# Spill semaphores for the shared Q and attention-output buffer: regrouping the completion counts of the DRAM spills and the waits on them

A Trainium2 kernel in raw Bass, reviewed for correctness before it was run.

## The reference

~~~python
import numpy as np
import jax
import jax.numpy as jnp
def _softmax(x, axis=-1):
    return jax.nn.softmax(x, axis=axis)
def _gelu(x):
    return jax.nn.gelu(x, approximate=True)
def _silu(x):
    return jax.nn.silu(x)
def _sigmoid(x):
    return jax.nn.sigmoid(x)
def _layernorm(x, axis=-1, eps=1e-05):
    m = jnp.mean(x, axis=axis, keepdims=True)
    v = jnp.var(x, axis=axis, keepdims=True)
    return (x - m) / jnp.sqrt(v + eps)
def _scatter_add(tgt, idx, src, axis=0):
    return tgt.at[idx].add(src)
def _segment_sum(src, seg, n):
    return jax.ops.segment_sum(src, seg, n)
kernel_name = 'mk_flamingo_gated_d1_seqx_r8_93fcab'
def setup_inputs(seed: int=0):
    np.random.seed(seed)
    _w = jnp.asarray
    def _rec_inputs():
        import jax
        import jax.numpy as jnp
        _rk = jax.random.key(seed)
        x = -0.0003929 + 0.9999 * jax.random.normal(jax.random.fold_in(_rk, 1), (8, 56, 512), jnp.float32)
        _lenS = 56 - jax.random.randint(jax.random.fold_in(_rk, 7), (8,), 0, max(1, 56 // 4) + 1, jnp.int32)
        _lenS2 = 1500 - jax.random.randint(jax.random.fold_in(_rk, 8), (8,), 0, max(1, 1500 // 4) + 1, jnp.int32)
        _ctx_4096P = jax.random.normal(jax.random.fold_in(_rk, 11), (8, 16, 512), jnp.float32)
        _ctx_4096c = jax.random.dirichlet(jax.random.fold_in(_rk, 511), 0.3 * jnp.ones((16,), jnp.float32), (8, 1500))
        _ctx_4096t = jnp.einsum('bsk,bkd->bsd', _ctx_4096c, _ctx_4096P)
        _ctx_4096t = _ctx_4096t * jax.lax.rsqrt(jnp.mean(jnp.square(_ctx_4096t)) + 1e-12) * 0.953939
        ctx_4096 = 2.81802e-05 + 1.00001 * (_ctx_4096t + 0.3 * jax.random.normal(jax.random.fold_in(_rk, 611), (8, 1500, 512), jnp.float32))
        _g = jax.random.normal(jax.random.fold_in(_rk, 9001), (2, 1), jnp.float32)
        _g = jnp.sign(_g) * jnp.maximum(jnp.abs(_g), 1.0) + (_g == 0) * 1.0
        g_xattn = _g[0]
        g_ffn = _g[1]
        return (x, ctx_4096, g_xattn, g_ffn)
    x, ctx_4096, g_xattn, g_ffn = _rec_inputs()
    def _L0_xattn_setup():
        import jax, jax.numpy as jnp
        import numpy as np
        B, S, F = (2, 256, 512)
        HQ, HKV, D = (32, 8, 128)
        REP = HQ // HKV
        key = jax.random.key(seed)
        ks = jax.random.split(key, 6)
        scale = 0.02
        return {'query': jax.random.normal(ks[0], (B, S, F), jnp.float32), 'value': jax.random.normal(ks[1], (B, S, F), jnp.float32), 'wq': jax.random.normal(ks[2], (F, HQ * D), jnp.float32) * scale, 'wk': jax.random.normal(ks[3], (F, HKV * D), jnp.float32) * scale, 'wv': jax.random.normal(ks[4], (F, HKV * D), jnp.float32) * scale, 'wo': jax.random.normal(ks[5], (HQ * D, F), jnp.float32) * scale}
    _L0_xattn_all = _L0_xattn_setup()
    _L0_xattn_in = {k: v for k, v in _L0_xattn_all.items() if k in ('wq', 'wk', 'wv', 'wo')}
    del _L0_xattn_all
    def _L0_ffn_setup():
        import jax, jax.numpy as jnp
        import numpy as np
        LORA_SCALING = 1.0 / 2.0
        def _qlora_linear(x, wq, A, B):
            w = jnp.tile(wq, (1, 4))
            base = x @ w.T
            lora = x @ A.T @ B.T
            return base + lora * LORA_SCALING
        key = jax.random.key(seed)
        ks = jax.random.split(key, 10)
        d, h, r = (512, 1376, 2)
        return {'x': jax.random.normal(ks[0], (16, 1, d), dtype=jnp.float32), 'w1q': jax.random.normal(ks[1], (h, d // 4), dtype=jnp.float32) * 0.02, 'a1': jax.random.normal(ks[2], (r, d), dtype=jnp.float32) * 0.02, 'b1': jax.random.normal(ks[3], (h, r), dtype=jnp.float32) * 0.02, 'w3q': jax.random.normal(ks[4], (h, d // 4), dtype=jnp.float32) * 0.02, 'a3': jax.random.normal(ks[5], (r, d), dtype=jnp.float32) * 0.02, 'b3': jax.random.normal(ks[6], (h, r), dtype=jnp.float32) * 0.02, 'w2q': jax.random.normal(ks[7], (d, h // 4), dtype=jnp.float32) * 0.02, 'a2': jax.random.normal(ks[8], (r, h), dtype=jnp.float32) * 0.02, 'b2': jax.random.normal(ks[9], (d, r), dtype=jnp.float32) * 0.02}
    _L0_ffn_all = _L0_ffn_setup()
    _L0_ffn_in = {k: v for k, v in _L0_ffn_all.items() if k in ('w1q', 'a1', 'b1', 'w3q', 'a3', 'b3', 'w2q', 'a2', 'b2')}
    del _L0_ffn_all
    return {'x': x, 'ctx_4096': ctx_4096, 'g_xattn': g_xattn, 'g_ffn': g_ffn, 'L0_xattn_wq': _L0_xattn_in['wq'], 'L0_xattn_wk': _L0_xattn_in['wk'], 'L0_xattn_wv': _L0_xattn_in['wv'], 'L0_xattn_wo': _L0_xattn_in['wo'], 'L0_ffn_w1q': _L0_ffn_in['w1q'], 'L0_ffn_a1': _L0_ffn_in['a1'], 'L0_ffn_b1': _L0_ffn_in['b1'], 'L0_ffn_w3q': _L0_ffn_in['w3q'], 'L0_ffn_a3': _L0_ffn_in['a3'], 'L0_ffn_b3': _L0_ffn_in['b3'], 'L0_ffn_w2q': _L0_ffn_in['w2q'], 'L0_ffn_a2': _L0_ffn_in['a2'], 'L0_ffn_b2': _L0_ffn_in['b2']}
def reference(x, ctx_4096, g_xattn, g_ffn, L0_xattn_wq, L0_xattn_wk, L0_xattn_wv, L0_xattn_wo, L0_ffn_w1q, L0_ffn_a1, L0_ffn_b1, L0_ffn_w3q, L0_ffn_a3, L0_ffn_b3, L0_ffn_w2q, L0_ffn_a2, L0_ffn_b2):
    import jax
    import jax.numpy as jnp
    def _L0_xattn_ref(query, value, wq, wk, wv, wo):
        import jax, jax.numpy as jnp
        import numpy as np
        B, S, F = (2, 256, 512)
        HQ, HKV, D = (32, 8, 128)
        REP = HQ // HKV
        key = value
        b, tq, _ = query.shape
        tk = key.shape[1]
        q = (query @ wq).reshape(b, tq, HQ, D)
        k = (key @ wk).reshape(b, tk, HKV, D)
        v = (value @ wv).reshape(b, tk, HKV, D)
        k = jnp.repeat(k, REP, axis=2)
        v = jnp.repeat(v, REP, axis=2)
        q = q * (1.0 / jnp.sqrt(jnp.asarray(D, q.dtype)))
        scores = jnp.einsum('bqhd,bkhd->bhqk', q, k)
        probs = jax.nn.softmax(scores, axis=-1)
        out = jnp.einsum('bhqk,bkhd->bqhd', probs, v).reshape(b, tq, HQ * D)
        return out @ wo
    def _L0_ffn_ref(x, w1q, a1, b1, w3q, a3, b3, w2q, a2, b2):
        import jax, jax.numpy as jnp
        import numpy as np
        LORA_SCALING = 1.0 / 2.0
        def _qlora_linear(x, wq, A, B):
            w = jnp.tile(wq, (1, 4))
            base = x @ w.T
            lora = x @ A.T @ B.T
            return base + lora * LORA_SCALING
        gate = jax.nn.silu(_qlora_linear(x, w1q, a1, b1))
        up = _qlora_linear(x, w3q, a3, b3)
        return _qlora_linear(gate * up, w2q, a2, b2)
    x = x + jnp.tanh(g_xattn[0]) * _L0_xattn_ref(_layernorm(x, axis=-1), ctx_4096, L0_xattn_wq, L0_xattn_wk, L0_xattn_wv, L0_xattn_wo)
    x = x + jnp.tanh(g_ffn[0]) * _L0_ffn_ref(_layernorm(x, axis=-1), L0_ffn_w1q, L0_ffn_a1, L0_ffn_b1, L0_ffn_w3q, L0_ffn_a3, L0_ffn_b3, L0_ffn_w2q, L0_ffn_a2, L0_ffn_b2)
    return x
_drawn_inputs = setup_inputs
def setup_inputs(seed=0):
    import zlib
    import numpy as np
    out = dict(_drawn_inputs(seed))
    spreads = {}
    factors = {'L0_xattn_wq': 3.655,
     'L0_xattn_wk': 3.659,
     'L0_ffn_a1': 8.0,
     'L0_ffn_b1': 8.0,
     'L0_ffn_a3': 8.0,
     'L0_ffn_b3': 8.0,
     'L0_ffn_a2': 8.0,
     'L0_ffn_b2': 8.0}
    for name, (base, spread) in spreads.items():
        noise = np.random.default_rng([zlib.crc32(name.encode()), seed]).standard_normal(out[name].shape)
        drawn = base * np.exp(spread * noise) if base else spread * noise
        out[name] = jnp.asarray(drawn.astype(out[name].dtype))
    for name, factor in factors.items():
        out[name] = (out[name] * factor).astype(out[name].dtype)
    return out
~~~

## The kernel before

This version passed the check below.

Parts that the change does not touch are left out, as marked.

~~~python
from contextlib import ExitStack
import concourse.bass as bass
from concourse import mybir
F32 = mybir.dt.float32
F32R = mybir.dt.float32r
ALU = mybir.AluOpType
ACT = mybir.ActivationFunctionType
AX = mybir.AxisListType
B, TQ, F = 8, 56, 512
TK = 1500
HQ, HKV, D = 32, 8, 128
REP = HQ // HKV
HID = 1376
EPS = 1e-5
SCALE = 1.0 / float(D) ** 0.5
LORA = 0.5
NF = F // 128
TOK = B * TQ
TT = 112
NT = TOK // TT
G = 2
PAIRS = HKV // G
GH = HQ // G
QUARTERS = 4
CH = 125
NCH = TK // CH
PCH = (2, 4, 2, 4)
PC0 = tuple(sum(PCH[:q]) for q in range(QUARTERS))
PW = tuple(n * CH for n in PCH)
P0 = tuple(n * CH for n in PC0)
THIRDS = 3
T3 = TK // THIRDS
ROWS = 2 * TQ
CPB = 4
NPT = NCH // CPB
VW = 2 * D
HEADS4 = 4
NG4 = HQ // HEADS4
W4 = NF * HEADS4 * D
HQR = HID // 4
HCUT = [(0, 128), (128, 128), (256, HQR - 256)]
HCH = [(q * HQR + o, n, j) for q in range(4) for j, (o, n) in enumerate(HCUT)]
LN_USES = NF
Q_USES = HQ
V_USES = NCH
BODY = 2 * V_USES + PAIRS * (QUARTERS + 1)
GROUP = QUARTERS + B * BODY - QUARTERS
MAIN0 = LN_USES + Q_USES
END = MAIN0 + G * GROUP
U_V01 = 0
U_K = {1: V_USES, 2: V_USES + 5}
U_O = {0: V_USES + 4, 1: V_USES + 9, 2: V_USES + 10 + 16, 3: V_USES + 10 + 17 + 4}
U_KV = V_USES + 10
U_K0 = V_USES + 10 + 17
LOADS_G = 2 + B * QUARTERS
L_MAIN = NG4
L_WO = L_MAIN + G * LOADS_G
L_FFN = L_WO + NG4
def flamingo_kernel(nc, x, ctx, gx, gf, wq, wk, wv, wo, w1, w3, w2, a13, a2, b13, b2, out, q_dram, o_dram):
    es = ExitStack()
    with es:
        def sb(name, shape, dt=F32):
            return es.enter_context(nc.sbuf_tensor(name, shape, dt))
        def sem(name):
            return es.enter_context(nc.semaphore(name))
        stage = sb("stage", [128, 2, W4])
        wk_hi = sb("wk_hi", [128, W4], F32R)
        wk_lo = sb("wk_lo", [128, W4], F32R)
        wv_hi = sb("wv_hi", [128, W4], F32R)
        wv_lo = sb("wv_lo", [128, W4], F32R)
        cx_hi = sb("cx_hi", [128, NF * TK], F32R)
        cx_lo = sb("cx_lo", [128, NF * TK], F32R)
        v_hi = sb("v_hi", [128, NCH * VW], F32R)
        v_lo = sb("v_lo", [128, NCH * VW], F32R)
        k_hi = sb("k_hi", [128, TK], F32R)
        k_lo = sb("k_lo", [128, TK], F32R)
        qo = sb("qo", [128, GH * TOK])
        qs_hi = sb("qs_hi", [128, GH * TQ], F32R)
        qs_lo = sb("qs_lo", [128, GH * TQ], F32R)
        p_sb = sb("p_sb", [128, 2 * TK])
        pt = sb("pt", [128, NPT * CPB * 4 * ROWS], F32R)
        otmp = sb("otmp", [128, 2 * ROWS])
        ident = sb("ident", [128, 128])
        negmax = sb("negmax", [128, 2])
        psum_row = sb("psum_row", [128, 2])
        rinv = sb("rinv", [128, 2])
        stats = sb("stats", [128, NT, 6])
        mv = sb("mv", [128, NT, 2])
        std = sb("std", [128, NT])
        rstd = sb("rstd", [128, NT])
        gates = sb("gates", [128, 2])
        tgate = sb("tgate", [128, 2])
        a13_raw = sb("a13_raw", [128, NF, 4])
        a13_hi = sb("a13_hi", [128, NF, 4], F32R)
        a13_lo = sb("a13_lo", [128, NF, 4], F32R)
        a2_sb = sb("a2_sb", [128, len(HCH), 2])
        banks = es.enter_context(nc.psum_tensor("banks", [128, 8, 512], F32))
        ring = [banks[:, 6, :], banks[:, 7, :]]
        def w4(t):
            return t[:, :].rearrange("p (f n) -> p f n", f=NF)
        wkh, wkl, wvh, wvl = w4(wk_hi), w4(wk_lo), w4(wv_hi), w4(wv_lo)
        def part(t, q):
            return t[:, NF * P0[q]:NF * (P0[q] + PW[q])]
        cxh = [part(cx_hi, q).rearrange("p (f t) -> p f t", f=NF) for q in range(QUARTERS)]
        cxl = [part(cx_lo, q).rearrange("p (f t) -> p f t", f=NF) for q in range(QUARTERS)]
        vh = v_hi[:, :].rearrange("p (c n) -> p c n", c=NCH)
        vl = v_lo[:, :].rearrange("p (c n) -> p c n", c=NCH)
        qo3 = qo[:, :].rearrange("p (h t) -> p h t", h=GH)
        qsh3 = qs_hi[:, :].rearrange("p (h t) -> p h t", h=GH)
        qsl3 = qs_lo[:, :].rearrange("p (h t) -> p h t", h=GH)
        ph = p_sb[:, :].rearrange("p (h t) -> p h t", h=2)
        pt6 = pt[:, :].rearrange("p (g c s h r) -> p g c s h r", g=NPT, c=CPB, s=2, h=2)
        pt3 = pt[:, :].rearrange("p (c n) -> p c n", c=NCH)
        blk_hi = [cx_hi[:, s * W4:(s + 1) * W4].rearrange("p (f n) -> p f n", f=NF) for s in range(2)]
        blk_lo = [cx_lo[:, s * W4:(s + 1) * W4].rearrange("p (f n) -> p f n", f=NF) for s in range(2)]
        x_t = p_sb[0:TT, 0:NT * F].rearrange("p (t n) -> p t n", t=NT)
        XNW = F + 128
        xn_t = qo[0:TT, 0:NT * XNW].rearrange("p (t n) -> p t n", t=NT)
        xT = pt[:, 0:10 * TOK].rearrange("p (s f t) -> p s f t", s=2, f=NF + 1)
        ot_hi = [wk_hi[:, 0:HEADS4 * TOK], wv_hi[:, 0:HEADS4 * TOK]]
        ot_lo = [wk_lo[:, 0:HEADS4 * TOK], wv_lo[:, 0:HEADS4 * TOK]]
        w1h, w1l = cx_hi[:, 2 * W4:2 * W4 + HID], cx_lo[:, 2 * W4:2 * W4 + HID]
        w3h, w3l = v_hi[:, 0:HID], v_lo[:, 0:HID]
        w2h = v_hi[:, HID:HID + 3 * F].rearrange("p (j n) -> p j n", j=3)
        w2l = v_lo[:, HID:HID + 3 * F].rearrange("p (j n) -> p j n", j=3)
        o0 = NT * XNW
        b13_sb = qo[0:4, o0:o0 + 2 * HID].rearrange("p (s n) -> p s n", s=2)
        o0 += 2 * HID
        b2_sb = qo[0:2, o0:o0 + F]
        o0 += F
        t13 = qo[0:4, o0:o0 + TOK]
        o0 += TOK
        t2 = qo[0:2, o0:o0 + TOK]
        flat = stage[:, :, :].rearrange("p s n -> p (s n)")
        act_t = [flat[:, i * TOK:(i + 1) * TOK] for i in range(2)]
        asum = flat[:, 2 * TOK:5 * TOK].rearrange("p (j t) -> p j t", j=3)
        sig_t = [p_sb[:, NT * F + i * TOK:NT * F + (i + 1) * TOK] for i in range(2)]
        ash = k_hi[:, 0:3 * TOK].rearrange("p (j t) -> p j t", j=3)
        asl = k_lo[:, 0:3 * TOK].rearrange("p (j t) -> p j t", j=3)
        x_loaded = sem("x_loaded")
        small_loaded = sem("small_loaded")
        ident_zeroed = sem("ident_zeroed")
        ident_ready = sem("ident_ready")
        staged = [sem("staged0"), sem("staged1")]
        split_hi = sem("split_hi")
        split_done = sem("split_done")
        ln_step = sem("ln_step")
        var_ready = sem("var_ready")
        std_ready = sem("std_ready")
        xn_ready = sem("xn_ready")
        use_full = sem("use_full")
        use_hi = sem("use_hi")
        use_done = sem("use_done")
        q_spilled = [sem(f"q_spilled{j}") for j in range(4)]
        q_loaded = sem("q_loaded")
        qs_hi_ready = sem("qs_hi_ready")
        qs_ready = sem("qs_ready")
        score_full = sem("score_full")
        max_ready = sem("max_ready")
        exp_ready = sem("exp_ready")
        recip_ready = sem("recip_ready")
        prob_ready = sem("prob_ready")
        tr_full = sem("tr_full")
        tr_hi = sem("tr_hi")
        tr_done = sem("tr_done")
        o_spilled = sem("o_spilled")
        o_loaded = [sem(f"o_loaded{j}") for j in range(4)]
        ot_hi_ready = sem("ot_hi_ready")
        ot_ready = sem("ot_ready")
        blk_used = sem("blk_used")
        y_full = sem("y_full")
        gate_ready = sem("gate_ready")
        x1_ready = sem("x1_ready")
        bz_zeroed = sem("bz_zeroed")
        b_loaded = sem("b_loaded")
        a_hi = sem("a_hi")
        a_ready = sem("a_ready")
        t13_full = sem("t13_full")
        t13_ready = sem("t13_ready")
        h_full = sem("h_full")
        h_exp = sem("h_exp")
        ffn_step = sem("ffn_step")
        act_ready = sem("act_ready")
        t2_full = sem("t2_full")
        t2_ready = sem("t2_ready")
        as_hi = sem("as_hi")
        as_ready = sem("as_ready")
        y2_full = sem("y2_full")
        out_ready = sem("out_ready")
        out_stored = sem("out_stored")
        block = es.enter_context(nc.Block())
        def first_use(g, b):
            return MAIN0 + g * GROUP + QUARTERS + b * BODY
        @block.sync
        def _(sp):
            def load(slot, width, src):
                sp.dma_start(stage[:, slot, 0:width], src).then_inc(staged[slot], 16)
            sp.dma_start(x_t, x.rearrange("(t p) n -> p t n", p=TT)).then_inc(x_loaded, 16)
            load(0, W4, wq[0])
            load(1, W4, wq[1])
            sp.dma_start(gates[:, 0:1], gx.partition_broadcast(128)).then_inc(small_loaded, 16)
            sp.dma_start(gates[:, 1:2], gf.partition_broadcast(128)).then_inc(small_loaded, 16)
            sp.dma_start(a13_raw[:, :, :], a13).then_inc(small_loaded, 16)
            sp.dma_start(a2_sb[:, :, :], a2).then_inc(small_loaded, 16)
            def spill_q(k):
                sp.wait_ge(use_done, LN_USES + HEADS4 * (k + 1))
                sp.dma_start(q_dram[k // 4][:, (k % 4) * HEADS4 * TOK:(k % 4 + 1) * HEADS4 * TOK],
                             qo[:, (k % 4) * HEADS4 * TOK:(k % 4 + 1) * HEADS4 * TOK]).then_inc(q_spilled[k % 4], 16)
            for k in range(2, NG4):
                sp.wait_ge(split_done, k - 1)
                load(k % 2, W4, wq[k])
                spill_q(k - 2)
            spill_q(NG4 - 2)
            spill_q(NG4 - 1)
            with sp.Fori(0, G) as g:
                n0 = g * LOADS_G + L_MAIN
                sp.wait_ge(split_done, n0 - 1)
                load(0, W4, wk[g])
                sp.wait_ge(split_done, n0)
                load(1, W4, wv[g])
                for q in range(QUARTERS):
                    sp.wait_ge(split_done, n0 + 1 + q)
                    load(q % 2, NF * PW[q], part(ctx[0], q))
                sp.wait_ge(o_spilled, g * 16)
                for j in range(4):
                    sp.wait_ge(q_spilled[j], 2 * 16)
                sp.dma_start(qo[:, :], q_dram[g]).then_inc(q_loaded, 16)
                with sp.Fori(1, B) as b:
                    for q in range(QUARTERS):
                        sp.wait_ge(split_done, g * LOADS_G + b * QUARTERS + (L_MAIN + 1 + q))
                        load(q % 2, NF * PW[q], part(ctx[b], q))
                sp.wait_ge(use_done, (g + 1) * GROUP + MAIN0)
                sp.dma_start(o_dram[g], qo[:, :]).then_inc(o_spilled, 16)
            for k in range(NG4):
                n = L_WO + k
                sp.wait_ge(split_done, n - 1)
                load(n % 2, W4, wo[(k + 4) % NG4])
                if k == 2:
                    sp.wait_ge(o_spilled, G * 16)
                if 2 <= k < 6:
                    sp.wait_ge(ot_ready, k - 1)
                    c = slice((k - 2) * HEADS4 * TOK, (k - 1) * HEADS4 * TOK)
                    sp.dma_start(qo[:, c], o_dram[0][:, c]).then_inc(o_loaded[k - 2], 16)
            for i, (w, width) in enumerate(((w1, HID), (w3, HID), (w2, 3 * F))):
                sp.wait_ge(split_done, L_FFN + i - 1)
                load((L_FFN + i) % 2, width, w)
            sp.dma_start(x_t, x.rearrange("(t p) n -> p t n", p=TT)).then_inc(x_loaded, 16)
            sp.wait_ge(bz_zeroed, 1)
            sp.dma_start(b13_sb[0:2, 0, :], b13[0]).then_inc(b_loaded, 16)
            sp.dma_start(b13_sb[2:4, 1, :], b13[1]).then_inc(b_loaded, 16)
            sp.dma_start(b2_sb, b2).then_inc(b_loaded, 16)
            for t in range(NT):
                sp.wait_ge(out_ready, t + 1)
                sp.dma_start(out[t * TT:(t + 1) * TT, :], x_t[:, t, :]).then_inc(out_stored, 16)
            sp.wait_ge(out_stored, NT * 16)
            sp.wait_ge(small_loaded, 4 * 16)
        @block.gpsimd
        def _(pool):
            nc.gpsimd.memset(ident[:, :], 0.0).then_inc(ident_zeroed, 1)
            pool.wait_ge(ident_zeroed, 1)
            nc.gpsimd.affine_select(out=ident[:, :], in_=ident[:, :], compare_op=ALU.not_equal, fill=1.0,
                                    base=0, pattern=[[-1, 128]], channel_multiplier=1).then_inc(ident_ready, 1)
            def lo_part(n, slot, width, hi, lo):
                pool.wait_ge(split_hi, n + 1)
                nc.gpsimd.tensor_tensor(lo, stage[:, slot, 0:width], hi.bitcast(F32),
                                        ALU.subtract).then_inc(split_done, 1)
            for k in range(NG4):
                s = k % 2
                lo_part(k, s, W4, cx_hi[:, s * W4:(s + 1) * W4], cx_lo[:, s * W4:(s + 1) * W4])
            with pool.Fori(0, G) as g:
                n0 = g * LOADS_G + L_MAIN
                lo_part(n0, 0, W4, wk_hi[:, :], wk_lo[:, :])
                lo_part(n0 + 1, 1, W4, wv_hi[:, :], wv_lo[:, :])
                with pool.Fori(0, B) as b:
                    for q in range(QUARTERS):
                        lo_part(g * LOADS_G + b * QUARTERS + (L_MAIN + 2 + q), q % 2, NF * PW[q],
                                part(cx_hi, q), part(cx_lo, q))
            for k in range(NG4):
                s = k % 2
                lo_part(L_WO + k, s, W4, cx_hi[:, s * W4:(s + 1) * W4], cx_lo[:, s * W4:(s + 1) * W4])
            lo_part(L_FFN, 0, HID, w1h, w1l)
            lo_part(L_FFN + 1, 1, HID, w3h, w3l)
            lo_part(L_FFN + 2, 0, 3 * F, v_hi[:, HID:HID + 3 * F], v_lo[:, HID:HID + 3 * F])
        @block.scalar
        def _(act):
            copy = ACT.Copy
            def hi_part(n, slot, turn, width, hi):
                act.wait_ge(staged[slot], (turn + 1) * 16)
                nc.scalar.activation(hi, stage[:, slot, 0:width], copy).then_inc(split_hi, 1)
            def take(n, dst, src):
                act.wait_ge(use_full, n + 1)
                nc.scalar.activation(dst, src, copy).then_inc(use_hi, 1)
            def layernorm_std(i):
                act.wait_ge(var_ready, i + 1)
                nc.scalar.activation(std[0:TT, :], std[0:TT, :], ACT.Sqrt).then_inc(std_ready, 1)
            layernorm_std(0)
            hi_part(0, 0, 0, W4, cx_hi[:, 0:W4])
            hi_part(1, 1, 0, W4, cx_hi[:, W4:2 * W4])
            for f in range(NF):
                take(f, xT[:, 0, f, :], ring[f % 2][:, 0:TOK])
            for k in range(NG4):
                for j in range(HEADS4):
                    n = LN_USES + k * HEADS4 + j
                    if k >= 4 and j == 0:
                        act.wait_ge(q_spilled[k % 4], 16)
                    h = (k % 4) * HEADS4 + j
                    act.wait_ge(use_full, n + 1)
                    nc.scalar.activation(qo[:, h * TOK:(h + 1) * TOK], ring[n % 2][:, 0:TOK], copy,
                                         scale=SCALE).then_inc(use_done, 1)
                if k + 2 < NG4:
                    s = k % 2
                    hi_part(k + 2, s, (k + 2) // 2, W4, cx_hi[:, s * W4:(s + 1) * W4])
            def k_use(n, bank, q):
                take(n, k_hi[:, P0[q]:P0[q] + PW[q]], ring[bank][:, 0:PW[q]])
            def v_use(n, bank, c):
                take(n, vh[0:CH, c, :], ring[bank][0:CH, 0:VW])
            def o_use(n, bank):
                take(n, otmp[:, :], ring[bank][:, 2 * ROWS:4 * ROWS])
            def exp_half(step, h):
                act.wait_ge(max_ready, step * 2 + h + 1)
                nc.scalar.activation(ph[0:ROWS, h, :].rearrange("p (t n) -> p t n", t=THIRDS),
                                     banks[0:ROWS, 3 * h:3 * h + 3, 0:T3], ACT.Exp, bias=negmax[0:ROWS, h:h + 1],
                                     accum_out=psum_row[0:ROWS, h:h + 1]).then_inc(exp_ready, 1)
            def transposed(step):
                for j in range(NPT):
                    act.wait_ge(tr_full, step * NPT + j + 1)
                    for h in range(2):
                        ins = nc.scalar.activation(
                            pt6[0:CH, j, :, 0, h, :],
                            banks[0:CH, 3 * h + j, 0:CPB * ROWS].rearrange("p (c r) -> p c r", c=CPB), copy)
                    ins.then_inc(tr_hi, 1)
            def body(g, b, last):
                u = first_use(g, b)
                step = (g * B + b) * PAIRS
                nc.scalar.activation(qsh3, qo3[:, :, bass.ts(b, TQ)], copy).then_inc(qs_hi_ready, 1)
                for c in range(V_USES):
                    v_use(u + c, c % 2, c)
                for p in (0, 1):
                    k0 = U_K[p + 1]
                    exp_half(step + p, 0)
                    k_use(u + k0, k0 % 2, 0)
                    exp_half(step + p, 1)
                    k_use(u + k0 + 1, (k0 + 1) % 2, 1)
                    k_use(u + k0 + 2, k0 % 2, 2)
                    transposed(step + p)
                    k_use(u + k0 + 3, (k0 + 1) % 2, 3)
                    o_use(u + U_O[p], U_O[p] % 2)
                for q in range(QUARTERS):
                    n = U_KV + q + PC0[q]
                    if q == 0:
                        exp_half(step + 2, 0)
                    if q == 3:
                        transposed(step + 2)
                    k_use(u + n, n % 2, q)
                    if q == 0:
                        exp_half(step + 2, 1)
                    for c in range(PCH[q]):
                        v_use(u + n + 1 + c, (n + 1 + c) % 2, PC0[q] + c)
                    if not last:
                        m = (g * LOADS_G + (b + 1) * QUARTERS + (L_MAIN + 2 + q))
                        hi_part(m, q % 2, g * (LOADS_G // 2) + (b + 1) * 2 + (L_MAIN // 2 + 1 + q // 2), NF * PW[q], part(cx_hi, q))
                exp_half(step + 3, 0)
                exp_half(step + 3, 1)
                o_use(u + U_O[2], U_O[2] % 2)
                if not last:
                    for q in range(3):
                        k_use(u + U_K0 + q, (U_K0 + q) % 2, q)
                transposed(step + 3)
                if not last:
                    k_use(u + U_K0 + 3, (U_K0 + 3) % 2, 3)
                    o_use(u + U_O[3], U_O[3] % 2)
                else:
                    o_use(u + U_O[3] - QUARTERS, U_O[3] % 2)
            with act.Fori(0, G) as g:
                t0 = g * (LOADS_G // 2) + L_MAIN // 2
                hi_part(g * LOADS_G + L_MAIN, 0, t0, W4, wk_hi[:, :])
                hi_part(g * LOADS_G + L_MAIN + 1, 1, t0, W4, wv_hi[:, :])
                for q in range(QUARTERS):
                    hi_part(g * LOADS_G + (L_MAIN + 2 + q), q % 2, t0 + 1 + q // 2, NF * PW[q], part(cx_hi, q))
                for q in range(QUARTERS):
                    k_use(first_use(g, 0) - QUARTERS + q, q % 2, q)
                act.wait_ge(q_loaded, (g + 1) * 16)
                with act.Fori(0, B - 1) as b:
                    body(g, b, False)
                body(g, B - 1, True)
            act.wait_ge(small_loaded, 4 * 16)
            nc.scalar.activation(tgate[:, :], gates[:, :], ACT.Tanh).then_inc(gate_ready, 1)
            nc.scalar.activation(a13_hi[:, :, :], a13_raw[:, :, :], copy).then_inc(a_hi, 1)
            for k in range(NG4):
                n, s = L_WO + k, k % 2
                if k >= 2:
                    act.wait_ge(blk_used, k - 1)
                hi_part(n, s, n // 2, W4, cx_hi[:, s * W4:(s + 1) * W4])
                if k >= 4:
                    act.wait_ge(o_loaded[k - 4], 16)
                nc.scalar.activation(ot_hi[s], qo[:, (k % 4) * HEADS4 * TOK:(k % 4 + 1) * HEADS4 * TOK],
                                     copy).then_inc(ot_hi_ready, 1)
            hi_part(L_FFN, 0, L_FFN // 2, HID, w1h)
            hi_part(L_FFN + 1, 1, L_FFN // 2, HID, w3h)
            hi_part(L_FFN + 2, 0, L_FFN // 2 + 1, 3 * F, v_hi[:, HID:HID + 3 * F])
            layernorm_std(1)
            for f in range(NF + 1):
                take(END + f, xT[:, 0, f, :], ring[f % 2][:, 0:TOK])
            act.wait_ge(t13_full, 1)
            nc.scalar.activation(t13, ring[1][0:4, 0:TOK], copy, scale=LORA).then_inc(t13_ready, 1)
            for c, (_, n, _) in enumerate(HCH):
                act.wait_ge(h_full, c + 1)
                if c >= 2:
                    act.wait_ge(act_ready, c - 1)
                nc.scalar.activation(sig_t[c % 2][0:n, :], banks[0:n, c % 2, 0:TOK], ACT.Exp,
                                     scale=-1.0).then_inc(h_exp, 1)
            act.wait_ge(t2_full, 1)
            nc.scalar.activation(t2, ring[0][0:2, 0:TOK], copy, scale=LORA).then_inc(t2_ready, 1)
            act.wait_ge(act_ready, len(HCH))
            for j, (_, n) in enumerate(HCUT):
                nc.scalar.activation(ash[0:n, j, :], asum[0:n, j, :], copy).then_inc(as_hi, 1)
        @block.vector
        def _(dve):
            def rest(n, dst, src, hi, skipped=Q_USES):
                dve.wait_ge(use_hi, n + 1 - skipped)
                nc.vector.tensor_tensor(dst, src, hi.bitcast(F32), ALU.subtract).then_inc(use_done, 1)
            def layernorm(i, xs):
                for t in range(NT):
                    nc.vector.bn_stats(stats[0:TT, t, :], x_t[:, t, :]).then_inc(ln_step, 1)
                for t in range(NT):
                    dve.wait_ge(ln_step, step_of[0] + t + 1)
                    nc.vector.bn_aggr(mv[0:TT, t, :], stats[0:TT, t, :]).then_inc(ln_step, 1)
                dve.wait_ge(ln_step, step_of[0] + 2 * NT)
                nc.vector.tensor_scalar(std[0:TT, :], mv[0:TT, :, 1], EPS, None, ALU.add).then_inc(var_ready, 1)
                dve.wait_ge(std_ready, i + 1)
                nc.vector.reciprocal(rstd[0:TT, :], std[0:TT, :]).then_inc(ln_step, 1)
                dve.wait_ge(ln_step, step_of[0] + 2 * NT + 1)
                for t in range(NT):
                    ins = nc.vector.tensor_scalar(xn_t[:, t, 0:F], x_t[:, t, :], mv[0:TT, t, 0:1], rstd[0:TT, t:t + 1],
                                                  ALU.subtract, ALU.mult)
                    if not xs:
                        ins.then_inc(xn_ready, 1)
                        continue
                    ins.then_inc(ln_step, 1)
# ... lines 440 to 476 left out
            def body(g, b, last):
# ... lines 478 to 518 left out
                if not last:
                    k_use(u + U_K0 + 3, (U_K0 + 3) % 2, 3)
                    o_use(u + U_O[3], U_O[3] % 2, b, 3)
                else:
                    o_use(u + U_O[3] - QUARTERS, U_O[3] % 2, b, 3)
            with dve.Fori(0, G) as g:
# ... lines 525 to 530 left out
            nc.vector.tensor_tensor(a13_lo[:, :, :], a13_raw[:, :, :], a13_hi[:, :, :].bitcast(F32),
                                    ALU.subtract).then_inc(a_ready, 1)
            for k in range(NG4):
                dve.wait_ge(ot_hi_ready, k + 1)
                nc.vector.tensor_tensor(ot_lo[k % 2], qo[:, (k % 4) * HEADS4 * TOK:(k % 4 + 1) * HEADS4 * TOK],
                                        ot_hi[k % 2].bitcast(F32), ALU.subtract).then_inc(ot_ready, 1)
            dve.wait_ge(ot_ready, NG4)
            nc.vector.memset(b13_sb, 0.0).then_inc(bz_zeroed, 1)
            dve.wait_ge(gate_ready, 1)
# ... lines 540 to 554 left out
            for c, (_, n, j) in enumerate(HCH):
# ... lines 556 to 567 left out
                if c < 3:
                    nc.vector.tensor_copy(asum[0:n, j, :], ac).then_inc(act_ready, 1)
                else:
                    nc.vector.tensor_tensor(asum[0:n, j, :], asum[0:n, j, :], ac, ALU.add).then_inc(act_ready, 1)
            for j, (_, n) in enumerate(HCUT):
# ... lines 573 to 580 left out
        def _(pe):
# ... lines 582 to 598 left out
            pe.wait_ge(use_done, LN_USES)
            for k in range(NG4):
                pe.wait_ge(split_done, k + 1)
                wh, wl = blk_hi[k % 2], blk_lo[k % 2]
                for j in range(HEADS4):
                    n = LN_USES + k * HEADS4 + j
                    bank_free(n)
                    for f in range(NF):
# ... lines 607 to 658 left out
            def body(g, b, last):
# ... lines 660 to 690 left out
                if not last:
                    pe.wait_ge(split_done, n1 + 4)
                    k_use(u + U_K0 + 3, (U_K0 + 3) % 2, 0, 3)
                    weigh(u + U_O[3], U_O[3] % 2, step + 3, 3)
                else:
                    weigh(u + U_O[3] - QUARTERS, U_O[3] % 2, step + 3, 3)
            with pe.Fori(0, G) as g:
# ... lines 698 to 703 left out
            pe.wait_ge(tr_done, G * B * PAIRS * NPT)
            for k in range(NG4):
                pe.wait_ge(split_done, L_WO + k + 1)
                pe.wait_ge(ot_ready, k + 1)
                wh, wl = blk_hi[k % 2], blk_lo[k % 2]
                for j in range(HEADS4):
                    for t in range(NT):
                        c = slice(j * TOK + t * TT, j * TOK + (t + 1) * TT)
                        first, last = k == 0 and j == 0, k == NG4 - 1 and j == HEADS4 - 1
                        ins = three(banks[0:TT, t, :], ot_hi[k % 2][:, c], ot_lo[k % 2][:, c], wh[:, j, :], wl[:, j, :],
                                    first, last)
                        if last:
                            ins.then_inc(y_full, 1)
                if k < NG4 - 1:
                    ins.then_inc(blk_used, 1)
            pe.wait_ge(xn_ready, 2 * NT)
# ... lines 720 to 754 left out
def kernel(x, ctx_4096, g_xattn, g_ffn, L0_xattn_wq, L0_xattn_wk, L0_xattn_wv, L0_xattn_wo, L0_ffn_w1q,
# ... lines 756 to 771 left out
    arrays = {
# ... lines 773 to 775 left out
        "gf": c(np.asarray(g_ffn)[:1]),
        "wq": blocks(L0_xattn_wq, NG4),
        "wk": blocks(L0_xattn_wk, G),
        "wv": blocks(L0_xattn_wv, G),
        "wo": c(np.asarray(L0_xattn_wo).reshape(NG4, HEADS4, D, F).transpose(0, 2, 1, 3).reshape(NG4, 128, -1)),
        "w1": c(np.asarray(L0_ffn_w1q).T),
        "w3": c(np.asarray(L0_ffn_w3q).T),
# ... lines 783 to 789 left out
    args = [nc.dram_tensor(n, a.shape, mybir.dt.from_np(a.dtype), kind="ExternalInput").ap() for n, a in arrays.items()]
    out = nc.dram_tensor("out", (TOK, F), F32, kind="ExternalOutput").ap()
    q_dram = nc.dram_tensor("q_dram", (G, 128, GH * TOK), F32).ap()
    o_dram = nc.dram_tensor("o_dram", (G, 128, GH * TOK), F32).ap()
    flamingo_kernel(nc, *args, out, q_dram, o_dram)
    r = run(nc, [arrays], core_ids=[0])
    return r.results[0]["out"].reshape(B, TQ, F)
~~~

## The change

The buffer `qo` holds the scaled queries, which go to `q_dram` in eight spills. It then holds each group's attention output, which goes to `o_dram` once per trip of the group loop. The change puts the last query spill and the output spills on one semaphore, `qo_spilled`, so that a single count tells the sync engine when the latest spill out of `qo` has landed. The wait thresholds for `q_spilled[3]`, for the reload of `qo` and for the output-projection phase are adjusted to match.

~~~diff
--- before.py
+++ after.py
@@ -162,9 +162,9 @@
         prob_ready = sem("prob_ready")
         tr_full = sem("tr_full")
         tr_hi = sem("tr_hi")
         tr_done = sem("tr_done")
-        o_spilled = sem("o_spilled")
+        qo_spilled = sem("qo_spilled")
         o_loaded = [sem(f"o_loaded{j}") for j in range(4)]
         ot_hi_ready = sem("ot_hi_ready")
         ot_ready = sem("ot_ready")
         blk_used = sem("blk_used")
@@ -204,9 +204,9 @@
             sp.dma_start(a2_sb[:, :, :], a2).then_inc(small_loaded, 16)
             def spill_q(k):
                 sp.wait_ge(use_done, LN_USES + HEADS4 * (k + 1))
                 sp.dma_start(q_dram[k // 4][:, (k % 4) * HEADS4 * TOK:(k % 4 + 1) * HEADS4 * TOK],
-                             qo[:, (k % 4) * HEADS4 * TOK:(k % 4 + 1) * HEADS4 * TOK]).then_inc(q_spilled[k % 4], 16)
+                             qo[:, (k % 4) * HEADS4 * TOK:(k % 4 + 1) * HEADS4 * TOK]).then_inc(qo_spilled if k == NG4 - 1 else q_spilled[k % 4], 16)
             for k in range(2, NG4):
                 sp.wait_ge(split_done, k - 1)
                 load(k % 2, W4, wq[k])
                 spill_q(k - 2)
@@ -220,24 +220,24 @@
                 load(1, W4, wv[g])
                 for q in range(QUARTERS):
                     sp.wait_ge(split_done, n0 + 1 + q)
                     load(q % 2, NF * PW[q], part(ctx[0], q))
-                sp.wait_ge(o_spilled, g * 16)
+                sp.wait_ge(qo_spilled, (g + 1) * 16)
                 for j in range(4):
-                    sp.wait_ge(q_spilled[j], 2 * 16)
+                    sp.wait_ge(q_spilled[j], (2 if j < 3 else 1) * 16)
                 sp.dma_start(qo[:, :], q_dram[g]).then_inc(q_loaded, 16)
                 with sp.Fori(1, B) as b:
                     for q in range(QUARTERS):
                         sp.wait_ge(split_done, g * LOADS_G + b * QUARTERS + (L_MAIN + 1 + q))
                         load(q % 2, NF * PW[q], part(ctx[b], q))
                 sp.wait_ge(use_done, (g + 1) * GROUP + MAIN0)
-                sp.dma_start(o_dram[g], qo[:, :]).then_inc(o_spilled, 16)
+                sp.dma_start(o_dram[g], qo[:, :]).then_inc(qo_spilled, 16)
             for k in range(NG4):
                 n = L_WO + k
                 sp.wait_ge(split_done, n - 1)
                 load(n % 2, W4, wo[(k + 4) % NG4])
                 if k == 2:
-                    sp.wait_ge(o_spilled, G * 16)
+                    sp.wait_ge(qo_spilled, (G + 1) * 16)
                 if 2 <= k < 6:
                     sp.wait_ge(ot_ready, k - 1)
                     c = slice((k - 2) * HEADS4 * TOK, (k - 1) * HEADS4 * TOK)
                     sp.dma_start(qo[:, c], o_dram[0][:, c]).then_inc(o_loaded[k - 2], 16)
~~~

## The check

The check is the build for the chip, then a run in the instruction-level simulator with its race detector on. The run must end, and the outputs must be finite and agree with the reference within bounds. The ways it can end:

A. it passes
B. a data race: two accesses to the same memory (SBUF, PSUM or DRAM) that nothing orders, a PSUM bank conflict among them
C. a semaphore race: a wait that different increments can meet, or an increment or clear that is not ordered with a wait and can change what the wait sees
D. deadlock or hang: instructions wait on each other for ever, whether the build finds the cycle, the simulator stops, or the run times out
E. NaN or inf turns up in an output or on the way
F. wrong values: finite, but they differ from the reference by more than the check allows
G. a read of memory that was never written or still holds another tile's data, or an access out of bounds
H. the build refuses the kernel: no space, an operand or instruction that the hardware rules do not allow, or a check of the builder such as low-precision accumulation
I. the chip stops the program with an error

## The review, before the run

**Increments on `qo_spilled`.** `NG4` is 32/4 = 8, so `k == NG4 - 1` selects only spill 7, which adds 16. Each of the `G` = 2 group trips adds 16 through `sp.dma_start(o_dram[g], qo[:, :]).then_inc(qo_spilled, 16)`. The total is 48.

**Waits on `qo_spilled`.** All the visible ones are on the sync engine.
- Trip g=0 waits for 16, trip g=1 for 32, and the tail at `k == 2` for `(G + 1) * 16` = 48. Every threshold is reachable and none is too low.

**Can different increments meet one wait?** This place deserves the least trust, because several DMAs now share one count. The Trainium skill's DMA page warns that two DMAs in flight on one semaphore can satisfy a wait with partial counts.
- The order on the sync engine is: spill 7, wait 16, output spill 0, wait 32, output spill 1, wait 48.
- Output spill 0 is issued after the wait for 16 in the same trip, and output spill 1 after the wait for 32. At most one DMA that increments `qo_spilled` is therefore in flight at any time.
- A wait for 16 can only mean that spill 7 has landed; 32 adds output spill 0, and 48 adds output spill 1.

**Counts on `q_spilled`.** Indices 0 to 2 still get two spills each (k and k+4), 32 in all, and the sync wait is still 32. Index 3 now gets only spill 3, and its wait is `(2 if j < 3 else 1) * 16` = 16.
- The scalar engine waits `act.wait_ge(q_spilled[k % 4], 16)` for k = 4 to 7. At k = 7 this needs spill 3, which still goes to `q_spilled[3]`, because `k == NG4 - 1` is false for k = 3.
- For j < 3 the second spill waits on `use_done` from activations that follow the scalar wait. That separation is unchanged.

**Buffer `qo`.**
- The reload at g=0 overwrites all of it. Spills 0 to 6 are covered by the `q_spilled` waits and spill 7 by `qo_spilled >= 16`.
- The reload at g=1 must follow the read by output spill 0, which `qo_spilled >= 32` gives.
- The tail loads from `o_dram[0]` overwrite `qo` only after 48, so output spill 1 has finished reading. The wait `ot_ready >= k - 1` still protects the split that reads the same columns.
- Compute writes to `qo` in a group come after `q_loaded`, on which the scalar engine waits `(g + 1) * 16`. That count is untouched.

**DRAM.**
- `q_dram[0]` is written by spills 0 to 3 and read at g=0 after `q_spilled[0..3]`.
- `q_dram[1]` is written by spills 4 to 7 and read at g=1. Spills 4 to 6 are covered by 32 on indices 0 to 2, and spill 7 by the wait for 16 in the first trip.
- `o_dram[0]` is written at g=0 and read in the tail, ordered by the waits for 32 and 48.

**Deadlock.** Spill 7 depends on `use_done >= LN_USES + 32`, which the Q activations supply without anything from the group loop. The old code also waited for spill 7 here, through `q_spilled[3] >= 32`, so no new dependency appears. Output spill 0 still depends on `use_done` at the end of its group, before the g=1 wait.

**Names and build.** The shown uses of `o_spilled` are all renamed. The left-out parts cover mainly vector, tensor and host code. Those engines reach `qo` behind waits such as `qs_hi_ready`, `ot_hi_ready` or `ot_ready`, so they have no need of the old name. The six lines left out in the vector group loop are about what the K uses, one wait and two bodies need. The semaphore count is the same, and `(g + 1) * 16` has the form already used for `q_loaded`.

**Numerics, shapes and PSUM.** No operand, address, arithmetic or bank use changes, so these stay as in the passing version.

Chances: A 94%, B 1.5%, C 2.5%, D 0.7%, E 0.1%, F 0.3%, G 0.2%, H 0.6%, I 0.1%.

Forecast: A.

## The result

The version passed the check.

## An earlier try

An earlier version of this change deadlocked:

~~~text
DeadlockException: Deadlock detected!
simulate(): machine quiescent with 42 timeline(s) still parked — deadlock:
  core 0 I-1230: parked on SemWait { wait: SyncWait { sync_type: semaphore, id: 113, ant_name: Some("use_hi"), wait_mode: sem_ge_reg, wait_value: None, wait_reg: Some("DVE_tmp_1227") }, receive_overhead_ns: 7 }
  core 0 I-1232: parked on DeviceAcquire { device: Engine { engine: DVE, component: WAIT_STAGE }, role: OTHER, parts: DeviceParts { mask: 65535, mode: 0 } }
  core 0 I-2552: parked on DeviceAcquire { device: Engine { engine: PE, component: WAIT_STAGE }, role: OTHER, parts: DeviceParts { mask: 65535, mode: 0 } }
  core 0 I-2552: parked on SemWait { wait: SyncWait { sync_type: semaphore, id: 114, ant_name: Some("use_done"), wait_mode: sem_ge_imm, wait_value: Some(33), wait_reg: None }, receive_overhead_ns: 29 }
  core 0 I-2553: parked on DeviceAcquire { device: Engine { engine: PE, component: WAIT_STAGE }, role: OTHER, parts: DeviceParts { mask: 65535, mode: 0 } }
  core 0 I-2554: parked on DeviceAcquire { device: Engine { engine: PE, component: WAIT_STAGE }, role: OTHER, parts: DeviceParts { mask: 65535, mode: 0 } }
[cut]
~~~

From that version to this one:

~~~diff
--- before.py
+++ after.py
@@ -296,19 +296,19 @@
             layernorm_std(0)
             hi_part(0, 0, 0, W4, cx_hi[:, 0:W4])
             hi_part(1, 1, 0, W4, cx_hi[:, W4:2 * W4])
             for f in range(NF):
                 take(f, xT[:, 0, f, :], ring[f % 2][:, 0:TOK])
             for k in range(NG4):
                 for j in range(HEADS4):
                     n = LN_USES + k * HEADS4 + j
                     if k >= 4 and j == 0:
-                        act.wait_ge(qo_spilled if k == NG4 - 1 else q_spilled[k % 4], 16)
+                        act.wait_ge(q_spilled[k % 4], 16)
                     h = (k % 4) * HEADS4 + j
                     act.wait_ge(use_full, n + 1)
                     nc.scalar.activation(qo[:, h * TOK:(h + 1) * TOK], ring[n % 2][:, 0:TOK], copy,
                                          scale=SCALE).then_inc(use_done, 1)
                 if k + 2 < NG4:
                     s = k % 2
                     hi_part(k + 2, s, (k + 2) // 2, W4, cx_hi[:, s * W4:(s + 1) * W4])
             def k_use(n, bank, q):
                 take(n, k_hi[:, P0[q]:P0[q] + PW[q]], ring[bank][:, 0:PW[q]])
~~~

## Why

**The scalar engine's wait at k = 7, which the earlier try decides.** `NG4` is 8, so `qo_spilled if k == NG4 - 1 else q_spilled[k % 4]` in `spill_q` moves only spill 7. Spill 3 still increments `q_spilled[3]`. Before block 7 overwrites the last quarter of `qo`, the scalar engine must know that spill 3 has read that quarter. `act.wait_ge(q_spilled[k % 4], 16)` says this. Spill 3 waits for `use_done` of 4 + 4·4 = 20, which the four layernorm uses and blocks 0 to 3 supply, so the wait points backwards in code order.

The earlier try put `qo_spilled` in this wait for k = 7. In scalar code order that wait stands before the four activations of block 7. On the sync engine, spill 7 is the first source of `qo_spilled`, and it stands behind `sp.wait_ge(use_done, LN_USES + HEADS4 * (k + 1))`, which is 4 + 32 = 36. After block 6 the count is 4 + 28 = 32, and only block 7 can raise it. The scalar engine waited for spill 7, and spill 7 waited for the scalar engine.

The log fits. A tensor-engine instruction is parked on `use_done` at 33, the first value that needs an activation of block 7. The scalar and sync waits themselves are not in the printed part of the log. Restoring this one line is the only difference shown between the two versions, and the check then passes.

**One semaphore for three spills.** `qo_spilled` receives 16 from spill 7 and 16 from each of the two output spills. On the sync engine the order is spill 7, wait for 16, output spill 0, wait for 32, output spill 1, wait for 48. The wait `sp.wait_ge(qo_spilled, (g + 1) * 16)` stands before the output spill of the same trip. No two of these DMAs are therefore in flight together, and each threshold has one meaning.

Three slips would have left a threshold wrong; none was run:
- Leaving `g * 16` would let trip 0 reload `qo` with no wait on `qo_spilled` for spill 7. Trip 1's wait would pass on spill 7's count.
- Leaving `G * 16` in the tail would leave output spill 1's count out of that wait.
- Leaving 32 for `q_spilled[3]` would hang the sync engine, because that semaphore now reaches only 16.

**The reload of `qo` and the DRAM copies.** Trip 0 reads `q_dram[0]`, written by spills 0 to 3, and overwrites all of `qo`, which spills 4 to 7 read. The waits are 32 on `q_spilled[0]` to `q_spilled[2]`, 16 on `q_spilled[3]`, and 16 on `qo_spilled`. Together they cover all eight spills. Trip 1 reads `q_dram[1]` after those waits and after its own wait for 32 on `qo_spilled`.

**Two spills on each of `q_spilled[0]` to `q_spilled[2]`.** Spill k + 4 needs `use_done` from activations that follow the scalar wait for 16. The second increment therefore cannot meet that wait.

**What is not settled.** The vector and tensor bodies are partly left out, so their accesses to `qo` rest on the pass and on being unchanged. The passes before and after the change do not show whether the new grouping is faster or saves anything; the number of semaphores is the same.

## On a chip

The pass leaves open how DMA completions arrive on a chip, where the Trainium skill's DMA page says that two DMAs in flight on one semaphore can meet a threshold before the earlier one has landed. The code answers this for `qo_spilled` by waiting out each spill before the next one is issued. No chip run is shown.

## The review in hindsight

The forecast was right. The step that decided it was the check that at k = 7 the scalar engine "needs spill 3, which still goes to `q_spilled[3]`, because `k == NG4 - 1` is false for k = 3". That is exactly the wait the earlier try had changed and deadlocked on. The in-flight argument, one spill at a time with waits at 16, 32 and 48, was also worked out with the right numbers.

It left one thing unsaid. The review named the shared count as the place of least trust, and its deadlock paragraph followed only the sync engine's dependence on `use_done`. The tighter spot was the scalar wait. Moving it to `qo_spilled`, as the renaming of spill 7's semaphore invites, closes a cycle through `use_done` at 36. The review found that wait correct but did not say how near it stood to a hang.

## What to carry to other kernels

When a DMA's completion moves to another semaphore, list every wait on the old one and ask which particular DMA each wait is for. A wait with the same index can be for an earlier DMA that did not move, and redirecting it to the later one can make an engine wait for its own later work. When several DMAs share one count and a wait names less than their total, check that the DMAs it counts are waited out before the next is issued, and add the earlier increments to every later threshold.
